# A change to a kernel

A Trainium2 kernel in raw Bass. Each change is traced through the code before it is run; then its result is given, and at the end why.

## The inputs

From the reference program:

~~~python
kernel_name = 'mk_flamingo_gated_d2_seqx_r4_d0e684'
~~~

The reference program's inputs, by name, type and shape:

~~~text
x: float32 [16, 100, 256]
ctx_1024: float32 [16, 361, 256]
g_xattn: float32 [2]
g_ffn: float32 [2]
L0_xattn_in_proj_weight: float32 [768, 256]
L0_xattn_in_proj_bias: float32 [768]
L0_xattn_out_proj_weight: float32 [256, 256]
L0_xattn_out_proj_bias: float32 [256]
L0_xattn_lambda_q1: float32 [8]
L0_xattn_lambda_k1: float32 [8]
L0_xattn_lambda_q2: float32 [8]
L0_xattn_lambda_k2: float32 [8]
L0_ffn_Wq: float32 [16, 16, 256]
L0_ffn_bq: float32 [16, 16]
L0_ffn_Wk: float32 [16, 16, 256]
L0_ffn_bk: float32 [16, 16]
L0_ffn_Wv: float32 [16, 16, 256]
L0_ffn_bv: float32 [16, 16]
L0_ffn_We: float32 [8, 256, 256]
L0_ffn_be: float32 [8, 256]
L0_ffn_Wsw: float32 [8, 256]
L0_ffn_bsw: float32 [8]
L0_ffn_gamma: float32 [256]
L0_ffn_beta: float32 [256]
L1_xattn_W: float32 [256, 512]
L1_xattn_b: float32 [256]
L1_ffn_Wr: float32 [256, 8]
L1_ffn_W1: float32 [8, 256, 384]
L1_ffn_W2: float32 [8, 384, 256]
L1_ffn_W3: float32 [8, 256, 384]
~~~

## The kernel

This version passes the check below. Parts that the changes do not touch are left out, as marked.

~~~python
from contextlib import ExitStack
import math
import concourse.bass as bass
from concourse import mybir
F32 = mybir.dt.float32
BF16 = mybir.dt.bfloat16
ALU = mybir.AluOpType
ACT = mybir.ActivationFunctionType
AX = mybir.AxisListType
B, T, D = 16, 100, 256
S = 361
H, HD = 16, 16
SUB = HD // 2
KC = D // 128
SC = 3
SP_ = SC * 128
SCALING = 1.0 / math.sqrt(SUB)
LAMBDA_INIT = 0.8 - 0.6 * math.exp(-0.3 * 0)
EPS = 1e-5
RING = 3
BRING = 4
K_PARTS = (0, 0, 0, 1, 1, 2)
Q_PARTS = (0, 1, 2, 0, 1, 0)
G = len(K_PARTS)
E = 8
CAP = int(1.2 * B * T / E)
# ... lines 27 to 29 left out
ROWS = 16 * G
def batch(off, i=None, stride=3):
    return (i, off, stride)
def later(n, d):
    return (n[0], n[1] + d, n[2])
def count(n, per, extra):
    return n[1] * per + extra if n[0] is None else n[0] * (n[2] * per) + (n[1] * per + extra)
def slot(n, ring=3):
    return n[1] % ring
# ... lines 39 to 41 left out
def uses_value(n, per, ring=None):
    return (uses(n, ring) + 1) * per
def exists(n, total=16):
    return n[0] is not None or 0 <= n[1] < total
def at(n, width=1):
    if n[0] is None:
        return slice(n[1] * width, n[1] * width + width)
    return bass.ds(n[0] * (n[2] * width) + n[1] * width, width)
def at_batch(tensor, n):
    return tensor[:, n[1], :] if n[0] is None else tensor[:, at(n), :].rearrange("p b d -> p (b d)")
def wait(eng, sem, value):
    if not isinstance(value, int) or value > 0:
        eng.wait_ge(sem, value)
def waits(eng, settled, *pairs):
    if all(isinstance(v, int) for _, v in pairs):
        for sem, value in pairs:
            wait(eng, sem, value)
        return
    values = [(sem, v if isinstance(v, int) else eng.snap(eng.to_reg(v))) for sem, v in pairs]
    eng.wait_ge(*settled)
    for sem, value in values:
        wait(eng, sem, value)
def schedule(eng, body, first, last, rolled=2, stride=3, turns=4):
    for n in range(first, rolled):
        body(batch(n, stride=stride))
    with eng.Fori(0, turns) as i:
        for u in range(stride):
            body(batch(rolled + u, i, stride))
    for n in range(rolled + stride * turns, last + 1):
        body(batch(n, stride=stride))
def cross_attention(nc, x, ctxT, w, X1, pooled, prefetch, prefetched, consts):
    with ExitStack() as ctx:
        sb = lambda name, shape, dt=F32: ctx.enter_context(nc.sbuf_tensor("a_" + name, shape, dt))
        ps = lambda name: ctx.enter_context(nc.psum_tensor("a_" + name, [128, 512], F32))
        sem = lambda name: nc.alloc_semaphore("a_" + name)
# ... lines 77 to 86 stand in the diff
        gate, tgate = sb("gate", [128, 1]), sb("tgate", [128, 1])
        coef = sb("coef", [128, 4, 4])
        xin = ring("xin", [T, D])
        ctxs = ring("ctx", [128, KC, S])
        Kst = ring("Kst", [ROWS + 2, H, SP_], BF16)
        Qst = ring("Qst", [ROWS + 2, H, 2 * T], BF16)
        V = ring("V", [128, SC, H, 32])
        mx = ring("mx", [T, 2 * H])
# ... lines 95 to 98 left out
        qf = sb("qf", [128, KC, 2, T])
# ... lines 100 to 102 left out
        mrow = [sb(f"mrow{a}", [H, 2, T], BF16) for a in range(2)]
        probs = [sb(f"probs{k}", [128, 4 * T]) for k in range(6)]
        O = sb("O", [128, 4, 2 * T])
# ... lines 106 to 115 stand in the diff
        kst_in = [sem(f"kst_in{s}") for s in range(RING)]
        qst_in = [sem(f"qst_in{s}") for s in range(RING)]
        mrow_in = [[sem(f"mrow_in{a}{s}") for s in range(RING)] for a in range(2)]
        ln_steps, rstd_ok, xn_ok = sem("ln_steps"), sem("rstd_ok"), sem("xn_ok")
        csum_ok = sem("csum_ok")
        qsplit, ksplit = sem("qsplit"), sem("ksplit")
        m_filled, m_reduced = sem("m_filled"), sem("m_reduced")
        e_filled, e_done = sem("e_filled"), sem("e_done")
        av_done, o_ok = sem("av_done"), sem("o_ok")
# ... lines 125 to 128 left out
        TURNS = [("f0", -1), ("f1", -1), ("p0", 2), ("p1", 2), ("p2", 2), ("f2", -1), ("p3", 2),
                 ("f3", -1), ("p4", 2), ("mA", 1), ("p5", 2), ("p6", 2), ("mB", 1)]
        NAMES = [u for u, _ in TURNS]
        filled = {u: sem("filled_" + u) for u in NAMES}
        taken = {u: sem("taken_" + u) for u in NAMES}
        bank = {u: pX[k % 2] for k, u in enumerate(NAMES)}
        def free_bank(eng, n, u):
            k = NAMES.index(u)
            before = [(n, *t) for t in TURNS[:k]][::-1] + [(later(n, -1), *t) for t in TURNS][::-1]
            for m, name, d in before:
# ... lines 139 to 159 stand in the diff
                nF, nM, nP, nL = later(n, -1), later(n, 1), later(n, 2), later(n, 3)
                if exists(nL):
                    load(nL)
                if exists(nF):
                    sp.dma_start(xres[slot(nF)][:], x[at(nF)]).then_inc(res_in[slot(nF)], 16)
# ... lines 165 to 171 left out
                if exists(nP):
                    waits(sp, loaded, (ksplit, count(nP, 4, 4)))
                    for g in range(G):
                        sp.dma_start(Kst[slot(nP)][16 * g:16 * g + 16, :, 0:S], kpart[:, K_PARTS[g]]).then_inc(kst_in[slot(nP)], 16)
                if exists(nM):
                    rows(nM, 1)
            def rows(n, a):
# ... lines 179 to 185 stand in the diff
                sp.dma_start(dst, src).then_inc(prefetched, 16)
            schedule(sp, body, 0, B, rolled=1)
            sp.wait_ge(part_ok, 2)
            sp.dma_start(pooled_dram, part[:]).then_inc(part_out, 16)
# ... lines 190 to 206 stand in the diff
                src = full[:].rearrange("p c s t -> p c (s t)") if full is qf else full[:]
                pool.tensor_copy(part[:, 0], src).then_inc(steps, 1)
                pool.wait_ge(steps, count(n, 4, 1))
                pool.tensor_tensor(rem[:], src, part[:, 0], ALU.subtract).then_inc(steps, 1)
                waits(pool, started, (steps, count(n, 4, 2)))
                pool.tensor_copy(part[:, 1], rem[:]).then_inc(steps, 1)
                pool.wait_ge(steps, count(n, 4, 3))
                pool.tensor_tensor(part[:, 2], rem[:], part[:, 1], ALU.subtract).then_inc(steps, 1)
            def body(n):
                nF, nP = later(n, -1), later(n, 2)
                if exists(nP):
# ... lines 218 to 223 stand in the diff
                    split(nP, qf, qrem, qpart, qsplit, taken["p1"], qst_in)
                    split(nP, kf, krem, kpart, ksplit, taken["p3"], kst_in)
            schedule(pool, body, -2, B)
        AT = dict(f0=0, f1=2, p0=3, p1=5, p2=7, f2=8, p3=9, f3=11, p4=12, mA=15, p5=16, p6=18, mB=24)
# ... lines 228 to 234 stand in the diff
                    return
                free_bank(pe, n, u)
# ... lines 237 to 271 left out
                elif u == "f3":
                    pe.wait_ge(taken["f2"], count(stage, 1, 1))
                    for c in range(KC):
                        mm = pe.matmul(X[0:T, 0:D], attnT[:, c, :], Wo[:, c, :], start=(c == 0), stop=(c == KC - 1))
# ... lines 276 to 281 stand in the diff
                for j in range(2):
                    h = 4 * q + 2 * half + j
                    mm = pe.matmul(pE[k % 2][:, 2 * T * j:2 * T * (j + 1)], Kst[slot(n)][:, h, 128 * c:128 * (c + 1)],
                                   Qst[slot(n)][:, h, :], start=True, stop=True)
                mm.then_inc(e_filled, 1)
            def m_tile(n, j):
# ... lines 288 to 305 stand in the diff
            def body(n):
                for k in range(24):
# ... lines 308 to 315 left out
                        if AT[u] == k:
                            use(n, u)
# ... lines 318 to 325 stand in the diff
                mm = pe.matmul(pM[0][0:B, 0:D], csum[:, c, :], W2[:, c, :], start=(c == 0), stop=(c == KC - 1))
# ... lines 327 to 333 stand in the diff
            dve.wait_ge(lam_exp, 1)
            dve.tensor_tensor(lam[:], lame[:, 1:2], lame[:, 0:1], ALU.subtract).then_inc(lam_ok, 1)
            dve.wait_ge(lam_ok, 1)
            dve.tensor_scalar(lam[:], lam[:], -LAMBDA_INIT, 1.0 - LAMBDA_INIT, ALU.add, ALU.mult).then_inc(lam_ok, 1)
            dve.memset(coef[:], 1.0 - LAMBDA_INIT).then_inc(coef_ok, 1)
            dve.wait_ge(lam_ok, 2)
            dve.wait_ge(coef_ok, 1)
            dve.tensor_scalar(coef[:, 1:4:2, :], coef[:, 1:4:2, :], 0.0, lam[:, 0:1], ALU.mult, ALU.add).then_inc(coef_ok, 1)
# ... lines 342 to 348 stand in the diff
                dve.bn_stats(stats[:], xin[s][:]).then_inc(ln_steps, 1)
                waits(dve, loaded, (ln_steps, count(n, 3, 1)))
# ... lines 351 to 357 left out
            def take(n, u):
# ... lines 359 to 363 left out
                if u == "p1":
                    wait(dve, qsplit, count(stage, 4, 0))
                    for s in range(2):
                        r = slice(64 * s, 64 * s + 64)
# ... lines 368 to 379 stand in the diff
                    if exists(m):
                        dve.wait_ge(mrow_in[a][slot(m)], uses_value(m, 32))
                    dve.tensor_scalar(mrow[a][:, 0, :], X[0:16, 0:T], -1.0, None, ALU.mult).then_inc(msplit[a], 1)
                    dve.wait_ge(msplit[a], count(stage, 1, 1))
                    dve.scalar_tensor_tensor(mrow[a][:, 1, :], X[0:16, 0:T], -1.0, mrow[a][:, 0, :], ALU.mult, ALU.subtract).then_inc(taken[u], 1)
# ... lines 385 to 396 left out
                elif u == "f3":
                    dve.wait_ge(resb_ok, count(stage, 1, 1))
                    dve.scalar_tensor_tensor(at_batch(X1, stage), X[0:T, 0:D], tgate[0:T, 0:1], xres[slot(stage)][:], ALU.mult, ALU.add).then_inc(taken[u], 1)
            def body(n):
                nM, nP = later(n, 1), later(n, 2)
# ... lines 402 to 421 stand in the diff
            dve.wait_ge(part_ok, 1)
# ... lines 423 to 428 stand in the diff
            act.wait_ge(weights_in, 16 * 7)
            def take(n, u):
                stage = later(n, dict(TURNS)[u])
# ... lines 432 to 435 left out
                if u == "p0":
                    wait(act, filled["p1"], count(stage, 1, 0))
                    act.activation(xnT[:].rearrange("p c t -> p (c t)"), X[:, 0:KC * T], ACT.Copy).then_inc(taken[u], 1)
                elif u in ("p2", "p3"):
                    m = int(u[1]) - 2
# ... lines 441 to 456 stand in the diff
                        if k >= 8 and k % 6 == 2:
                            sums_out(n, k // 6 - 1)
                        act.wait_ge(e_filled, count(n, 24, k + 1))
                        wait(act, av_done, count(n, 12, (k - 6) // 2 + 1))
# ... lines 461 to 479 stand in the diff
            for name, value in starts.items():
                pool.memset(c[name][:], value).then_inc(made, 1)
            pool.wait_ge(made, len(starts))
# ... lines 483 to 495 left out
            pool.tensor_copy(c["numbers"][:], whole[:]).then_inc(made, 1)
            pool.wait_ge(made, len(starts) + len(selects) + 2)
        @block.scalar
        def _(act):
            act.dma_start(c["tgates"][:], gates.partition_broadcast(128)).then_inc(gates_in, 16)
# ... lines 501 to 514 stand in the diff
    bslot = lambda n: slot(n, BRING)
    with ExitStack() as ctx:
        sb = lambda name, shape, dt=F32: ctx.enter_context(nc.sbuf_tensor("b_" + name, shape, dt))
        ps = lambda name: ctx.enter_context(nc.psum_tensor("b_" + name, [128, 512], F32))
        sem = lambda name: nc.alloc_semaphore("b_" + name)
        ring = lambda name, shape, dt=F32: [sb(f"{name}{s}", shape, dt) for s in range(BRING)]
        ident, identb, neg_half = consts["ident"], consts["identb"], consts["neg_half"]
        far_s, far_t = consts["far_s"], consts["far_t"]
        behind, floor = consts["behind"], consts["floor"]
        Wq, Wk, Wv, Wr, qkb, vb, rb = (W[n_] for n_ in ("wq", "wk", "wv", "wr", "qkb", "vb", "rb"))
        Kst = ring("Kst", [ROWS + 3, H, T], BF16)
        Qst = ring("Qst", [ROWS + 3, H, T], BF16)
        V = ring("V", [T, H, 32])
        mxr = ring("mxr", [T, H])
        mx = ring("mx", [T, H])
# ... lines 530 to 533 left out
        part = sb("part", [128, 3, 2 * KC, T], BF16)
        mrow, mrem = sb("mrow", [H, 3, T], BF16), sb("mrem", [H, T])
        probs = [sb(f"probs{k}", [T, 4 * T]) for k in range(4)]
        O = sb("O", [128, 4, T])
        expm = sb("expm", [T, H])
        later_sum, total = sb("later_sum", [T, H, HD + 1]), sb("total", [T, H, HD + 1])
# ... lines 540 to 546 stand in the diff
        ln_steps, rstd_ok, xn_ok = sem("ln_steps"), sem("rstd_ok"), sem("xn_ok")
        split_steps = sem("split_steps")
        m_filled, m_reduced, m_floored, m_steps = sem("m_filled"), sem("m_reduced"), sem("m_floored"), sem("m_steps")
        e_filled, e_done, av_done, o_ok = sem("e_filled"), sem("e_done"), sem("av_done"), sem("o_ok")
        expm_ok, f_steps, hid_kept = sem("expm_ok"), sem("f_steps"), sem("hid_kept")
        TURNS = [("f1", -1), ("f0", -1), ("p0", 3), ("p1", 3), ("mA", 1), ("f2", -1), ("p2", 3), ("f3", -1)]
        NAMES = [u for u, _ in TURNS]
        filled = {u: sem("filled_" + u) for u in NAMES}
        taken = {u: sem("taken_" + u) for u in NAMES}
        bank = {u: pX[k % 2] for k, u in enumerate(NAMES)}
        def free_bank(eng, n, u):
            k = NAMES.index(u)
            before = [(n, *t) for t in TURNS[:k]][::-1] + [(later(n, -1), *t) for t in TURNS][::-1]
            for m, name, d in before:
                if bank[name] is bank[u] and exists(later(m, d)):
                    wait(eng, taken[name], count(later(m, d), 1, 1))
                    return
        block = ctx.enter_context(nc.Block())
# ... lines 565 to 570 stand in the diff
                    waits(sp, loaded, (m_steps, count(nM, 3, 3)))
                    for r in range(3):
                        sp.dma_start(Qst[bslot(nM)][ROWS + r:ROWS + r + 1, :, :], mrow[:, r, :]).then_inc(mrow_in[bslot(nM)], 16)
                if exists(nP):
                    waits(sp, loaded, (e_filled, count(nP, 4, 4 * (1 - BRING))), (split_steps, count(nP, 4, 4)))
                    for g in range(G):
                        sp.dma_start(Qst[bslot(nP)][16 * g:16 * g + 16, :, :], part[:, Q_PARTS[g], 0:KC]).then_inc(qst_in[bslot(nP)], 16)
                        sp.dma_start(Kst[bslot(nP)][16 * g:16 * g + 16, :, :], part[:, K_PARTS[g], KC:2 * KC]).then_inc(kst_in[bslot(nP)], 16)
# ... lines 579 to 585 stand in the diff
                    pool.wait_ge(consts_ok, k)
                pool.memset(out, value).then_inc(consts_ok, 1)
            started = (consts_ok, len(inits))
            pool.wait_ge(*started)
            def body(n):
                nF, nP = later(n, -1), later(n, 3)
                if exists(nP):
                    pool.wait_ge(ln_steps, count(nP, 3, 3))
                    pool.tensor_tensor(rstd[:], ve[:], neg_half[0:T, :], ALU.pow).then_inc(rstd_ok, 1)
                if exists(nF):
                    waits(pool, started, (f_steps, count(nF, 4, 4)))
                    pool.tensor_copy(at_batch(HID, nF), hid[:]).then_inc(hid_kept, 1)
                if exists(nP):
                    for k in range(2):
                        pool.wait_ge(split_steps, count(nP, 4, 2 * k + 1))
                        out = part[:, 2] if k else rem[:]
                        pool.tensor_tensor(out, rem[:] if k else qk[:], part[:, k], ALU.subtract).then_inc(split_steps, 1)
            schedule(pool, body, -3, B, **run)
# ... lines 604 to 610 stand in the diff
                    return
                free_bank(pe, n, u)
# ... lines 613 to 645 left out
            def m_tile(n, k):
                if k == 0:
                    pe.wait_ge(qst_in[bslot(n)], uses_value(n, 16 * G))
                    pe.wait_ge(kst_in[bslot(n)], uses_value(n, 16 * G))
                wait(pe, m_reduced, count(n, 4, k - 1))
                pe.matmul(pM[k % 2][0:T, 0:4 * T], identb[0:T, 0:T], far_s[:], start=True, stop=True)
                for j in range(4):
                    mm = pe.matmul(pM[k % 2][0:T, T * j:T * (j + 1)], Qst[bslot(n)][0:ROWS, 4 * k + j, :],
# ... lines 654 to 659 stand in the diff
                pe.matmul(pE[k % 2][0:T, 0:4 * T], identb[0:T, 0:T], far_t[:], start=True, stop=True)
                for j in range(4):
# ... lines 662 to 674 left out
            def body(n):
                for step in ("m0 m1 f1 f0 m2 m3 p0 e0 p1 mA e1 f2 a0 p2 e2 a1 f3 e3 a2 a3").split():
                    k = int(step[1]) if step != "mA" else None
                    if step in NAMES:
                        use(n, step)
                    elif step[0] == "m":
                        if exists(later(n, 1)):
                            m_tile(later(n, 1), k)
                    elif exists(n):
                        (e_tile if step[0] == "e" else av)(n, k)
            schedule(pe, body, -3, B, **run)
        @block.vector
# ... lines 687 to 693 stand in the diff
                dve.bn_aggr(mv[:], stats[:]).then_inc(ln_steps, 1)
                dve.wait_ge(ln_steps, count(n, 3, 2))
# ... lines 696 to 744 left out
            def body(n):
                nM, nP = later(n, 1), later(n, 3)
# ... lines 747 to 770 left out
        def _(act):
# ... lines 772 to 793 left out
            def body(n):
                nF, nP = later(n, -1), later(n, 3)
# ... lines 796 to 833 left out
def running_count(dve, link, totals, bufs):
    a, b = bufs
    link(dve.memset(a[:, 0:1, :], 0.0))
    link(dve.tensor_copy(a[:, 1:B, :], totals[:, 0:B - 1, :]))
    for d in (1, 2, 4, 8):
# ... lines 839 to 845 stand in the diff
        ps = lambda name: ctx.enter_context(nc.psum_tensor("r_" + name, [128, 512], F32))
        sem = lambda name: nc.alloc_semaphore("r_" + name)
# ... lines 848 to 866 left out
        block = ctx.enter_context(nc.Block())
        @block.sync
        def _(sp):
            sp.dma_start(We[:], w["we"]).then_inc(we_in, 16)
            sp.dma_start(be[:].rearrange("p e d -> p (e d)"), w["be"].partition_broadcast(128)).then_inc(we_in, 16)
            sp.wait_ge(sent, 16 * B)
            ready = (sent, 16 * B)
            def body(n):
                nL = later(n, 2)
                if exists(nL, BLOCKS):
                    waits(sp, ready, (turned, count(nL, 1, -3)))
                    sp.dma_start(xs[slot(nL, 4)][:], table[at(nL, HALF), :]).then_inc(xs_in[slot(nL, 4)], 16)
                if exists(n, BLOCKS):
                    waits(sp, ready, (ys_ok, count(n, 1, 1)))
                    sp.dma_start(done_table[at(n, HALF), :], ys[slot(n, 2)][:]).then_inc(y_out[slot(n, 2)], 16)
            schedule(sp, body, **run)
            for h in range(2):
                sp.wait_ge(y_out[h], 16 * E)
        @block.scalar
        def _(act):
            act.wait_ge(diff_ok, 1)
            act.activation(expd[:], diff[:], ACT.Exp).then_inc(exp_ok, 1)
            def body(n):
                nL = later(n, 1)
                if exists(nL, BLOCKS):
                    act.wait_ge(turned, count(nL, 1, 1))
                    wait(act, y_ok, count(nL, 1, -1))
                    act.activation(xT[slot(nL, 2)][:].rearrange("p c t -> p (c t)"), pT[slot(nL, 2)][:, 0:KC * HALF], ACT.Copy).then_inc(xT_ok, 1)
            schedule(act, body, **run)
        @block.tensor
        def _(pe):
# ... lines 898 to 921 left out
        def _(dve):
# ... lines 923 to 952 left out
            def body(n):
                if exists(n, BLOCKS):
                    dve.wait_ge(y_ok, count(n, 1, 1))
                    m = later(n, -2)
                    if exists(m, BLOCKS):
                        dve.wait_ge(y_out[slot(m, 2)], uses_value(m, 16, 2))
                    e = uses(n, 2)
                    dve.tensor_tensor(ys[slot(n, 2)][:], pY[slot(n, 2)][0:HALF, 0:D],
                                      be[0:HALF].rearrange("p e f -> p (e f)")[:, bass.ds(e * D, D)], ALU.add).then_inc(ys_ok, 1)
            schedule(dve, body, **run)
# ... lines 963 to 969 stand in the diff
def middle(nc, W, X, EMB, HID, RL, weight_kept, pooled_dram, done_table, from_row, consts):
    with ExitStack() as ctx:
        sb = lambda name, shape, dt=F32: ctx.enter_context(nc.sbuf_tensor("m_" + name, shape, dt))
        ps = lambda name: ctx.enter_context(nc.psum_tensor("m_" + name, [128, 512], F32))
        sem = lambda name: nc.alloc_semaphore("m_" + name)
        pair = lambda make, name, *shape: [make(f"{name}{h}", *shape) for h in range(2)]
        tg, neg_half, ident = consts["tgates"], consts["neg_half"], consts["ident"]
# ... lines 977 to 987 left out
        STEPS = dict(A=4, B=5, D=4)
# ... lines 989 to 992 left out
        block = ctx.enter_context(nc.Block())
# ... lines 994 to 997 left out
        def _(sp):
            sp.dma_start(pooled[:].rearrange("p b d -> p (b d)"), pooled_dram.rearrange("b d -> (b d)").partition_broadcast(T)).then_inc(part_in, 16)
        @block.gpsimd
        def _(pool):
# ... lines 1002 to 1054 left out
            def body(n):
                turn(n, "C")
                turn(n, "R")
                multiply(n, "C")
                multiply(n, "R")
# ... lines 1060 to 1071 left out
            def body(n):
                turned_rows(n, "C")
                turned_rows(n, "R")
                m = at_stage(n, "R")
                if m:
                    waits(act, ready, (xn_ok["R"], count(m, 1, 1)))
                    act.activation(at_batch(EMB, m), xn["R"][slot(m, 2)][:], ACT.Copy).then_inc(kept, 1)
# ... lines 1079 to 1110 left out
                    step(m, "B", 1, lambda: dve.scalar_tensor_tensor(at_batch(X, m), temp[s][:], rstd["A"][s][:, 0:1], at_batch(X, m), ALU.mult, ALU.add))
# ... lines 1112 to 1153 left out
def second_mixture(nc, w, Ws, X, EMB, HID, RL, table, done_table, out, consts):
    U32, I32 = mybir.dt.uint32, mybir.dt.int32
    W13, W2s, ws_in, ws_value = Ws
    with ExitStack() as ctx:
        sb = lambda name, shape, dt=F32: ctx.enter_context(nc.sbuf_tensor("t_" + name, shape, dt))
        ps = lambda name: ctx.enter_context(nc.psum_tensor("t_" + name, [128, 512], F32))
        sem = lambda name: nc.alloc_semaphore("t_" + name)
# ... lines 1161 to 1165 left out
        work, masked, both, rank = (sb(n_, [T, B, E]) for n_ in ("work", "masked", "both", "rank"))
# ... lines 1167 to 1174 left out
        rows = [sb(f"rows{k}", [T, B], U32) for k in range(2)]
# ... lines 1176 to 1183 left out
        sent, summed, out_done = sem("sent"), sem("summed"), sem("out_done")
# ... lines 1185 to 1190 left out
        block = ctx.enter_context(nc.Block())
# ... lines 1192 to 1195 left out
            def body(n):
                nL, nY = later(n, 2), later(n, -1)
                if exists(nL, NB):
                    waits(sp, ready, (turned, count(nL, 1, -3)))
                    sp.dma_start(xs[slot(nL, 4)][:], table[at(nL, 128), :]).then_inc(xs_in[slot(nL, 4)], 16)
                if exists(nY, NB):
                    waits(sp, ready, (ys_ok, count(nY, 1, 1)))
                    sp.dma_start(done_table[at(nY, 128), :], ys[slot(nY, 2)][:]).then_inc(y_out[slot(nY, 2)], 16)
# ... lines 1204 to 1209 left out
        def _(pool):
            pool.wait_ge(rows_ok, 2)
            for b in range(B):
                for k in range(2):
                    pool.indirect_dma_start(table, bass.IndirectOffsetOnAxis(ap=rows[k][:, b:b + 1], axis=0), EMB[:, b, :], None,
                                            bounds_check=NB * 128 - 1, oob_is_err=False).then_inc(sent, 16)
            pool.wait_ge(sent, 16 * 2 * B)
            for h in range(2):
                pool.wait_ge(y_out[h], 16 * NB // 2)
            for b in range(B):
                for k, to in enumerate((HID, EMB)):
                    pool.indirect_dma_start(to[:, b, :], None, done_table, bass.IndirectOffsetOnAxis(ap=rows[k][:, b:b + 1], axis=0)).then_inc(got[b // 4], 16)
# ... lines 1222 to 1289 left out
        def _(dve):
# ... lines 1291 to 1329 left out
            def body(n):
# ... lines 1331 to 1337 left out
                if exists(nY, NB):
                    s, m = slot(nY, 2), later(nY, -2)
                    pairs = [(y_ok, count(nY, 1, 1))]
# ... lines 1341 to 1351 left out
def build(nc, a, out):
    with ExitStack() as ctx:
        sb = lambda name, shape, dt=F32: ctx.enter_context(nc.sbuf_tensor(name, shape, dt))
        dram = lambda name, shape: nc.dram_tensor(name, shape, F32, kind="Internal").ap()
        table0, done0 = dram("table0", [E * CAP, D]), dram("done0", [E * CAP, D])
        table1, done1 = dram("table1", [E1_BLOCKS * 128, D]), dram("done1", [E1_BLOCKS * 128, D])
        pooled_dram = dram("pooled_context", [B, D])
        X, EMB, HID = sb("X", [T, B, D]), sb("EMB", [T, B, D]), sb("HID", [T, B, D])
        RL, weight_kept = sb("RL", [T, B, E]), sb("weight_kept", [T, B])
        from_row = sb("from_row", [T, B], mybir.dt.uint32)
        W = {name: sb(name, shape) for name, shape in dict(
            b_wq=[128, KC, D], b_wk=[128, KC, D], b_wv=[128, KC, D], b_wr=[128, KC, E], b_qkb=[128, 2 * KC], b_vb=[128, D],
# ... lines 1364 to 1371 stand in the diff
            cross_attention(nc, a["x"], a["ctxT"], group("a_"), X, (W["m_w2"], W["m_b1"], pooled_dram), prefetch, prefetched, consts)
        W13, W2s = sb("W13", [128, E, 2, KC, HID2]), sb("W2s", [128, E, HID2 // 128, D])
        ws_in = nc.alloc_semaphore("ws_in")
        with nc.Block() as block:
            @block.sync
            def _(sp):
                sp.dma_start(W13[:], a["w13"]).then_inc(ws_in, 16)
# ... lines 1379 to 1385 stand in the diff
    import numpy as np
    i = {k: np.asarray(v) for k, v in inputs.items()}
# ... lines 1388 to 1390 left out
    def columns(v):
        return np.ascontiguousarray(v.reshape(-1, 128).T)
    win, bin_ = i["L0_xattn_in_proj_weight"], i["L0_xattn_in_proj_bias"]
    flat = lambda k: i["L0_ffn_" + k].reshape(D, D)
    W = i["L1_xattn_W"]
    up = np.stack([i["L1_ffn_W1"], i["L1_ffn_W3"]], axis=1)
    out = {
        "x": i["x"], "ctxT": i["ctx_1024"].reshape(B, S, KC, 128).transpose(0, 3, 2, 1),
# ... lines 1399 to 1406 stand in the diff
        "r_we": i["L0_ffn_We"].reshape(E, D, KC, 128).transpose(3, 0, 2, 1), "r_be": i["L0_ffn_be"].reshape(E * D),
        "m_w1": chunks(W[:, 0:D].T), "m_w2": chunks(W[:, D:].T), "m_wr2": chunks(i["L1_ffn_Wr"]), "m_b1": i["L1_xattn_b"],
# ... lines 1409 to 1423 left out
~~~

## The check

Each version is built for the chip and then run in the instruction-level simulator with its race detector on. The run must end, and the outputs must be finite and agree with the reference within bounds. A version can fail by a data race, a semaphore race, a deadlock, NaN or inf, wrong values, a read of memory that it has not written, or a refusal by the build. The simulator fills memory that was never written with NaN and refuses most reads of bytes that still belong to an earlier tile.

## Change 1, to the kernel above

~~~diff
--- before.py
+++ after.py
@@ -77,10 +77,12 @@
         ring = lambda name, shape, dt=F32: [sb(f"{name}{s}", shape, dt) for s in range(RING)]
         ident, neg_half = consts["ident"], consts["neg_half"]
         W2, b1, pooled_dram = pooled
+        summed = sb("summed", [128, S])
         csum, part = sb("csum", [128, KC, B]), sb("part", [B, D])
         Wq, Wk, Wv, Wo = (sb(n_, [128, KC, D]) for n_ in ("Wq", "Wk", "Wv", "Wo"))
         qb, kb = sb("qb", [128, KC]), sb("kb", [128, KC])
-        vb, ob = sb("vb", [128, D]), sb("ob", [128, D])
+        vb, ob = sb("vb", [128, KC]), sb("ob", [128, D])
+        vbs, both = sb("vbs", [128, KC, T]), sb("both", [128, 1])
         lamv = sb("lamv", [128, 4, SUB])
         lamp = sb("lamp", [128, 2, SUB])
         lamd, lame, lam = sb("lamd", [128, 2]), sb("lame", [128, 2]), sb("lam", [128, 1])
@@ -106,10 +108,12 @@
         rec, rc = sb("rec", [T, 2, 4, 4]), sb("rc", [T, 2, 4, 4])
         numer = sb("numer", [T, 2, 4, 4, HD])
         attn, attnT = sb("attn", [T, D]), sb("attnT", [128, KC, T])
-        pM, pE, pA, pX = ([ps(f"p{c}{s}") for s in range(2)] for c in "MEAX")
+        pM, pE, pX = ([ps(f"p{c}{s}") for s in range(k)] for c, k in (("M", 3), ("E", 2), ("X", 2)))
+        pA = ps("pA")
         weights_in, gates_in, consts_ok = sem("weights_in"), sem("gates_in"), sem("consts_ok")
         lam_prod, lam_dot, lam_exp, lam_ok, coef_ok = (sem(n_) for n_ in ("lam_prod", "lam_dot", "lam_exp", "lam_ok", "coef_ok"))
-        tgate_ok, ob_ok = sem("tgate_ok"), sem("ob_ok")
+        tgate_ok, vbs_ok, bias_ps, ob_ok = (sem(n_) for n_ in ("tgate_ok", "vbs_ok", "bias_ps", "ob_ok"))
+        ones_in, v_init = sem("ones_in"), sem("v_init")
         x_in = [sem(f"x_in{s}") for s in range(RING)]
         ctx_in = [sem(f"ctx_in{s}") for s in range(RING)]
         res_in = [sem(f"res_in{s}") for s in range(RING)]
@@ -139,21 +143,26 @@
                 if bank[name] is bank[u] and exists(later(m, d)):
                     wait(eng, taken[name], count(later(m, d), 1, 1))
                     return
+        def m_bank(n, j):
+            return (32 * n[1] + j) % 3
         block = ctx.enter_context(nc.Block())
         @block.sync
         def _(sp):
             loaded = (weights_in, 16 * 7)
-            for dst, name in ((Wq, "wq"), (Wk, "wk"), (Wv, "wv"), (Wo, "wo"), (qb, "qb"), (kb, "kb")):
+            sp.dma_start(xin[0][:], x[0:1]).then_inc(x_in[0], 16)
+            for dst, name in ((Wq, "wq"), (qb, "qb"), (Wk, "wk"), (kb, "kb")):
                 sp.dma_start(dst[:], w[name]).then_inc(weights_in, 16)
-            sp.dma_start(vb[:], w["vb"].partition_broadcast(128)).then_inc(weights_in, 16)
-            sp.dma_start(ob[:], w["ob"].partition_broadcast(128)).then_inc(gates_in, 16)
-            for k in range(4):
-                sp.dma_start(lamv[:, k, :], w["lam"][k].partition_broadcast(128)).then_inc(gates_in, 16)
-            sp.dma_start(gate[:], w["gate"].partition_broadcast(128)).then_inc(gates_in, 16)
+            sp.dma_start(ctxs[0][:], ctxT[0:1]).then_inc(ctx_in[0], 16)
+            for dst, name in ((Wv, "wv"), (Wo, "wo"), (vb, "vb")):
+                sp.dma_start(dst[:], w[name]).then_inc(weights_in, 16)
+            sp.wait_ge(consts["made"], consts["made_value"])
+            sp.wait_ge(consts_ok, RING)
+            for s in range(RING):
+                sp.dma_start(Kst[s][ROWS:ROWS + 2, :, 0:S], consts["onesb"][0:2 * H, :]).then_inc(ones_in, 16)
             def load(n):
                 waits(sp, loaded, (xn_ok, count(n, 1, 1 - RING)))
                 waits(sp, loaded, (filled["p6"], count(n, 1, 1 - RING)))
-                waits(sp, loaded, (csum_ok, count(n, 1, 1 - RING)))
+                waits(sp, loaded, (csum_ok, count(n, 2, 2 * (1 - RING))))
                 sp.dma_start(xin[slot(n)][:], x[at(n)]).then_inc(x_in[slot(n)], 16)
                 sp.dma_start(ctxs[slot(n)][:], ctxT[at(n)]).then_inc(ctx_in[slot(n)], 16)
             def body(n):
@@ -179,7 +188,6 @@
                 waits(sp, loaded, (taken["m" + "AB"[a]], count(n, 1, 1)))
                 for r in range(2):
                     sp.dma_start(Qst[slot(n)][ROWS + r:ROWS + r + 1, 8 * a:8 * a + 8, :], mrow[a][:, r, :]).then_inc(mrow_in[a][slot(n)], 16)
-            load(batch(0))
             for n in (-2, -1):
                 body(batch(n))
             for dst, src in prefetch:
@@ -190,17 +198,10 @@
             sp.wait_ge(part_out, 16)
         @block.gpsimd
         def _(pool):
-            zeros = [Kst[s][:, :, S:SP_] for s in range(RING)] + [V[s][:] for s in range(RING)] + [qf[:]]
-            ones = [Kst[s][ROWS:ROWS + 2, :, 0:S] for s in range(RING)]
-            ones += [V[s][0:r, c, :, HD:HD + 1] for s in range(RING) for c, r in enumerate((128, 128, S - 256))]
-            for k, part in enumerate(zeros + ones):
-                if k:
-                    pool.wait_ge(consts_ok, k)
-                pool.memset(part, 0.0 if k < len(zeros) else 1.0).then_inc(consts_ok, 1)
-            started = (tgate_ok, 1)
+            for s in range(RING):
+                pool.memset(Kst[s][:, :, S:SP_], 0.0).then_inc(consts_ok, 1)
+            started = (consts_ok, RING)
             pool.wait_ge(*started)
-            pool.tensor_scalar(ob[:], ob[:], tgate[:, 0:1], None, ALU.mult).then_inc(ob_ok, 1)
-            pool.wait_ge(ob_ok, 1)
             def split(n, full, rem, part, steps, ready, sent):
                 m = later(n, -1)
                 waits(pool, started, (ready, count(n, 1, 1)), *([(sent[slot(m)], uses_value(m, 16 * G))] if exists(m) else []))
@@ -218,6 +219,8 @@
                     pool.wait_ge(ln_steps, count(nP, 3, 3))
                     pool.tensor_tensor(rstd[:], ve[:], neg_half[0:T, :], ALU.pow).then_inc(rstd_ok, 1)
                 if exists(nF):
+                    if nF[0] is None and nF[1] == 0:
+                        pool.wait_ge(ob_ok, 2)
                     pool.wait_ge(res_in[slot(nF)], uses_value(nF, 16))
                     pool.tensor_tensor(xres[slot(nF)][:], xres[slot(nF)][:], ob[0:T, :], ALU.add).then_inc(resb_ok, 1)
                 if exists(nP):
@@ -228,7 +231,6 @@
         @block.tensor
         def _(pe):
             pe.wait_ge(weights_in, 16 * 7)
-            pe.wait_ge(consts_ok, 19)
             def use(n, u):
                 stage = later(n, dict(TURNS)[u])
                 if not exists(stage):
@@ -276,6 +278,10 @@
                 mm.then_inc(filled[u], 1)
             def e_tile(n, k):
                 q, c, half = k // 6, k % 6 // 2, k % 2
+                if n[0] is None and n[1] == k == 0:
+                    pe.wait_ge(consts_ok, RING)
+                    pe.wait_ge(ones_in, 16 * RING)
+                    pe.wait_ge(ob_ok, 1)
                 if k in (0, 12):
                     pe.wait_ge(mrow_in[k // 12][slot(n)], uses_value(n, 32))
                 wait(pe, e_done, count(n, 24, k - 1))
@@ -288,18 +294,20 @@
                 if j == 0:
                     pe.wait_ge(qst_in[slot(n)], uses_value(n, 16 * G))
                     pe.wait_ge(kst_in[slot(n)], uses_value(n, 16 * G))
-                wait(pe, m_reduced, count(n, 32, j - 1))
-                pe.matmul(pM[j % 2][0:T, 0:S], Qst[slot(n)][0:ROWS, j // 2, T * (j % 2):T * (j % 2 + 1)],
+                wait(pe, m_reduced, count(n, 32, j - 2))
+                pe.matmul(pM[m_bank(n, j)][0:T, 0:S], Qst[slot(n)][0:ROWS, j // 2, T * (j % 2):T * (j % 2 + 1)],
                           Kst[slot(n)][0:ROWS, j // 2, 0:S], start=True, stop=True).then_inc(m_filled, 1)
             def av(n, g):
                 q, c = g // 3, g % 3
                 if g == 0:
                     pe.wait_ge(taken["p6"], count(n, 1, 1))
+                    if n[0] is None and n[1] == 0:
+                        pe.wait_ge(v_init, 6)
                 if c == 0:
-                    wait(pe, o_ok, count(n, 4, q - 1))
+                    wait(pe, o_ok, count(n, 4, q))
                 pe.wait_ge(e_done, count(n, 24, 2 * g + 2))
                 for j in range(4):
-                    mm = pe.matmul(pA[q % 2][32 * j:32 * j + 32, 0:2 * T], V[slot(n)][:, c, 4 * q + j, :],
+                    mm = pe.matmul(pA[32 * j:32 * j + 32, 0:2 * T], V[slot(n)][:, c, 4 * q + j, :],
                                    probs[(2 * g + j // 2) % 6][:, 2 * T * (j % 2):2 * T * (j % 2 + 1)],
                                    start=(c == 0), stop=(c == SC - 1))
                 mm.then_inc(av_done, 1)
@@ -318,8 +326,13 @@
                 if exists(n):
                     av(n, 11)
                 use(n, "mB")
-            schedule(pe, body, -2, B)
-            pe.wait_ge(csum_ok, B)
+            body(batch(-2))
+            pe.wait_ge(vbs_ok, 1)
+            for c in range(KC):
+                mm = pe.matmul(pE[0][0:T, 0:D], vbs[:, c, :], Wo[:, c, :], start=(c == 0), stop=(c == KC - 1))
+            mm.then_inc(bias_ps, 1)
+            schedule(pe, body, -1, B)
+            pe.wait_ge(csum_ok, 2 * B)
             pe.wait_ge(prefetched, 16 * len(prefetch))
             pe.wait_ge(m_reduced, 32 * B)
             for c in range(KC):
@@ -327,7 +340,14 @@
             mm.then_inc(part_ps, 1)
         @block.vector
         def _(dve):
-            dve.wait_ge(gates_in, 16 * 6)
+            for s in range(RING):
+                dve.memset(V[s][:], 0.0).then_inc(v_init, 1)
+            dve.wait_ge(v_init, RING)
+            for s in range(RING):
+                dve.memset(V[s][:, 0:2, :, HD:HD + 1], 1.0).then_inc(v_init, 1)
+                dve.memset(V[s][0:S - 256, 2, :, HD:HD + 1], 1.0)
+            dve.memset(qf[:], 0.0)
+            dve.wait_ge(gates_in, 16 * 3)
             dve.tensor_tensor(lamp[:], lamv[:, 0:4:2, :], lamv[:, 1:4:2, :], ALU.mult).then_inc(lam_prod, 1)
             dve.wait_ge(lam_prod, 1)
             dve.tensor_reduce(lamd[:], lamp[:], AX.X, ALU.add).then_inc(lam_dot, 1)
@@ -342,7 +362,9 @@
             dve.wait_ge(coef_ok, 2)
             loaded = (weights_in, 16 * 7)
             dve.wait_ge(*loaded)
-            dve.wait_ge(consts_ok, 19)
+            dve.tensor_scalar(both[:], lam[:], 1.0 - LAMBDA_INIT, None, ALU.add).then_inc(coef_ok, 1)
+            dve.wait_ge(coef_ok, 3)
+            dve.tensor_scalar(vbs[:], vb[:].unsqueeze(2).broadcast_to([128, KC, T]), both[:, 0:1], None, ALU.mult).then_inc(vbs_ok, 1)
             def norm(n):
                 s = slot(n)
                 dve.wait_ge(x_in[s], uses_value(n, 16))
@@ -368,12 +390,6 @@
                         ins = dve.tensor_tensor(qf[r, :, s, :], X[r, 0:2 * T].rearrange("p (c t) -> p c t", c=KC),
                                                 qb[r, :].unsqueeze(2).broadcast_to([64, KC, T]), ALU.add)
                     ins.then_inc(taken[u], 1)
-                elif u in ("p4", "p5", "p6"):
-                    k = int(u[1]) - 4
-                    r = min(128, S - 128 * k)
-                    wait(dve, av_done, count(stage, 12, 12 * (1 - RING)))
-                    dve.tensor_tensor(V[slot(stage)][0:r, k, :, 0:HD], X[0:r, 0:D].rearrange("p (h d) -> p h d", h=H),
-                                      vb[0:r, :].rearrange("p (h d) -> p h d", h=H), ALU.add).then_inc(taken[u], 1)
                 elif u in ("mA", "mB"):
                     a = "AB".index(u[1])
                     m = later(stage, -1)
@@ -402,20 +418,23 @@
                 if exists(nP):
                     norm(nP)
                 for k in range(25):
-                    for u in ("f0", "f1", "p1", "f3", "p4", "mA", "p5", "p6", "mB"):
+                    for u in ("f0", "f1", "p1", "f3", "mA", "mB"):
                         if AT[u] == k - 1:
                             take(n, u)
                     if k == 1 and exists(nP):
                         norm_end(nP)
-                    if k == 10 and exists(nP):
-                        dve.wait_ge(ctx_in[slot(nP)], uses_value(nP, 16))
-                        dve.tensor_reduce(csum[:, :, at(nP)], ctxs[slot(nP)][:], AX.X, ALU.add).then_inc(csum_ok, 1)
                     if k < 24 and exists(nM):
                         for j in range(4 * k // 3, 4 * (k + 1) // 3):
                             dve.wait_ge(m_filled, count(nM, 32, j + 1))
-                            dve.tensor_reduce(mx[slot(nM)][:, j:j + 1], pM[j % 2][0:T, 0:S], AX.X, ALU.max).then_inc(m_reduced, 1)
+                            dve.tensor_reduce(mx[slot(nM)][:, j:j + 1], pM[m_bank(nM, j)][0:T, 0:S], AX.X, ALU.max).then_inc(m_reduced, 1)
                 take(n, "mB")
-            schedule(dve, body, -2, B)
+            body(batch(-2))
+            dve.wait_ge(bias_ps, 1)
+            dve.tensor_tensor(ob[0:T], ob[0:T], pE[0][0:T, 0:D], ALU.add).then_inc(ob_ok, 1)
+            dve.wait_ge(ob_ok, 1)
+            dve.wait_ge(tgate_ok, 1)
+            dve.tensor_scalar(ob[0:T], ob[0:T], tgate[0:T, 0:1], None, ALU.mult).then_inc(ob_ok, 1)
+            schedule(dve, body, -1, B)
             dve.wait_ge(part_ps, 1)
             dve.wait_ge(prefetched, 16 * len(prefetch))
             dve.scalar_tensor_tensor(part[:], pM[0][0:B, 0:D], 1.0 / S, b1[0:B, :], ALU.mult, ALU.add).then_inc(part_ok, 1)
@@ -423,6 +442,9 @@
             dve.tensor_scalar(part[:], part[:], consts["tgates"][0:B, 1:2], None, ALU.mult).then_inc(part_ok, 1)
         @block.scalar
         def _(act):
+            act.dma_start(lamv[:].rearrange("p k d -> p (k d)"), w["lam"].partition_broadcast(128)).then_inc(gates_in, 16)
+            act.dma_start(gate[:], w["gate"].partition_broadcast(128)).then_inc(gates_in, 16)
+            act.dma_start(ob[:], w["ob"].partition_broadcast(128)).then_inc(gates_in, 16)
             act.wait_ge(lam_dot, 1)
             act.activation(lame[:], lamd[:], ACT.Exp).then_inc(lam_exp, 1)
             act.activation(tgate[:], gate[:], ACT.Tanh).then_inc(tgate_ok, 1)
@@ -441,16 +463,28 @@
                     wait(act, ksplit, count(stage, 4, 0))
                     ins = act.activation(kf[:, m, :], X[:, 0:S], ACT.Identity, bias=kb[:, m:m + 1])
                     ins.then_inc(taken[u], 1)
+                elif u in ("p4", "p5", "p6"):
+                    k = int(u[1]) - 4
+                    r = min(128, S - 128 * k)
+                    wait(act, av_done, count(stage, 12, 12 * (1 - RING)))
+                    if stage[0] is None and stage[1] < RING:
+                        act.wait_ge(v_init, RING)
+                    act.activation(V[slot(stage)][0:r, k, :, 0:HD], X[0:r, 0:D].rearrange("p (h d) -> p h d", h=H), ACT.Copy).then_inc(taken[u], 1)
                 elif u == "f2":
                     wait(act, filled["f3"], count(stage, 1, 0))
                     act.activation(attnT[:].rearrange("p c t -> p (c t)"), X[:, 0:KC * T], ACT.Copy).then_inc(taken[u], 1)
+            started = (tgate_ok, 1)
+            def sum_context(n):
+                for c in range(KC):
+                    waits(act, started, (ctx_in[slot(n)], uses_value(n, 16)), (csum_ok, count(n, 2, c)))
+                    act.activation(summed[:], ctxs[slot(n)][:, c, :], ACT.Copy, accum_out=csum[:, c, at(n)]).then_inc(csum_ok, 1)
             def sums_out(n, q):
                 act.wait_ge(av_done, count(n, 12, 3 * q + 3))
                 wait(act, filled["f0" if q < 2 else "f1"], count(n, 1, 0))
-                act.activation(O[:, q, :], pA[q % 2][:, 0:2 * T], ACT.Copy).then_inc(o_ok, 1)
+                act.activation(O[:, q, :], pA[:, 0:2 * T], ACT.Copy).then_inc(o_ok, 1)
             def body(n):
                 for k in range(24):
-                    for u in ("p0", "p2", "p3", "f2"):
+                    for u in ("p0", "p2", "p3", "f2", "p4", "p5", "p6"):
                         if AT[u] == k - 1:
                             take(n, u)
                     if exists(n):
@@ -461,19 +495,30 @@
                         act.activation(probs[k % 6][:], pE[k % 2][:, 0:4 * T], ACT.Exp, scale=SCALING).then_inc(e_done, 1)
                 if exists(n):
                     sums_out(n, 3)
+                if exists(later(n, 2)):
+                    sum_context(later(n, 2))
             schedule(act, body, -2, B)
-def constants(nc, ctx, gates, tables):
+            act.wait_ge(csum_ok, 2 * B)
+def zeroed(tables, zero):
+    pairs = []
+    for table in tables:
+        rows = table.rearrange("(p k) d -> p (k d)", p=128)
+        for a in range(0, rows.shape[1], zero.shape[1]):
+            b = min(a + zero.shape[1], rows.shape[1])
+            pairs.append((rows[:, a:b], zero[:, 0:b - a]))
+    return pairs
+def constants(nc, ctx, gates):
     sb = lambda name, shape, dt=F32: ctx.enter_context(nc.sbuf_tensor("c_" + name, shape, dt))
     made = nc.alloc_semaphore("c_made")
-    c = dict(ident=sb("ident", [128, 128]), identb=sb("identb", [128, 128], BF16), neg_half=sb("neg_half", [128, 1]),
+    c = dict(onesb=sb("onesb", [3 * H, S], BF16), ident=sb("ident", [128, 128]), identb=sb("identb", [128, 128], BF16), neg_half=sb("neg_half", [128, 1]),
              far_s=sb("far_s", [T, 4 * T], BF16), far_t=sb("far_t", [T, 4 * T], BF16), behind=sb("behind", [T, T]),
              before=sb("before", [T, T]), ones=sb("ones", [T, T]), floor=sb("floor", [128, 1]),
              numbers=sb("numbers", [T, E1_BLOCKS]), zero=sb("zero", [128, 1024]), tgates=sb("tgates", [128, 4]))
     whole = sb("whole", [T, E1_BLOCKS], mybir.dt.int32)
+    starts = dict(ident=0.0, identb=0.0, neg_half=-0.5, far_s=0.0, far_t=0.0, behind=1.0, before=1.0, ones=1.0, floor=0.0, zero=0.0, onesb=1.0)
     gates_in, gates_ok = nc.alloc_semaphore("c_gates_in"), nc.alloc_semaphore("c_gates_ok")
-    c["tables_zero"] = nc.alloc_semaphore("c_tables_zero")
+    c["made"], c["made_value"] = made, len(starts)
     FAR = -1.0e30
-    starts = dict(ident=0.0, identb=0.0, neg_half=-0.5, far_s=0.0, far_t=0.0, behind=1.0, before=1.0, ones=1.0, floor=0.0, zero=0.0)
     with nc.Block() as block:
         @block.gpsimd
         def _(pool):
@@ -501,14 +546,6 @@
             act.wait_ge(gates_in, 16)
             act.activation(c["tgates"][:], c["tgates"][:], ACT.Tanh).then_inc(gates_ok, 1)
             act.wait_ge(gates_ok, 1)
-        @block.sync
-        def _(sp):
-            sp.wait_ge(made, len(starts))
-            for table in tables:
-                rows = table.rearrange("(p k) d -> p (k d)", p=128)
-                for a in range(0, rows.shape[1], 1024):
-                    b = min(a + 1024, rows.shape[1])
-                    sp.dma_start(rows[:, a:b], c["zero"][:, 0:b - a]).then_inc(c["tables_zero"], 16)
     return c
 def self_attention(nc, W, X1, EMB, HID, RL, consts):
     run = dict(rolled=2, stride=BRING, turns=2)
@@ -540,7 +577,7 @@
         rec = sb("rec", [T, H])
         hid, hidT = sb("hid", [T, D]), sb("hidT", [128, KC, T])
         pM, pE, pA, pX = ([ps(f"p{c}{s}") for s in range(2)] for c in "MEAX")
-        consts_ok = sem("consts_ok")
+        consts_ok, ones_in = sem("consts_ok"), sem("ones_in")
         qst_in = [sem(f"qst_in{s}") for s in range(BRING)]
         kst_in = [sem(f"kst_in{s}") for s in range(BRING)]
         mrow_in = [sem(f"mrow_in{s}") for s in range(BRING)]
@@ -565,6 +602,8 @@
         @block.sync
         def _(sp):
             loaded = (W["in"], W["in_value"])
+            for s in range(BRING):
+                sp.dma_start(Kst[s][ROWS:ROWS + 3, :, :], consts["onesb"][:, 0:T]).then_inc(ones_in, 16)
             def body(n):
                 nM, nP = later(n, 1), later(n, 3)
                 if exists(nM):
@@ -579,7 +618,7 @@
             schedule(sp, body, -3, B, **run)
         @block.gpsimd
         def _(pool):
-            inits = [(Kst[s][ROWS:ROWS + 3, :, :], 1.0) for s in range(BRING)] + [(V[s][:], 0.0) for s in range(BRING)]
+            inits = [(V[s][:], 0.0) for s in range(BRING)]
             inits += [(V[s][:, :, HD:HD + 1], 1.0) for s in range(BRING)]
             for k, (out, value) in enumerate(inits):
                 if k:
@@ -604,7 +643,7 @@
         @block.tensor
         def _(pe):
             pe.wait_ge(W["in"], W["in_value"])
-            pe.wait_ge(consts_ok, 3 * BRING)
+            pe.wait_ge(consts_ok, 2 * BRING)
             def use(n, u):
                 stage = later(n, dict(TURNS)[u])
                 if not exists(stage):
@@ -654,6 +693,8 @@
                                    Kst[bslot(n)][0:ROWS, 4 * k + j, :], start=False, stop=True, skip_group_check=True)
                 mm.then_inc(m_filled, 1)
             def e_tile(n, k):
+                if n[0] is None and n[1] == k == 0:
+                    pe.wait_ge(ones_in, 16 * BRING)
                 if k == 0:
                     pe.wait_ge(mrow_in[bslot(n)], uses_value(n, 48))
                 wait(pe, e_done, count(n, 4, k - 1))
@@ -687,7 +728,7 @@
         def _(dve):
             loaded = (W["in"], W["in_value"])
             dve.wait_ge(*loaded)
-            dve.wait_ge(consts_ok, 3 * BRING)
+            dve.wait_ge(consts_ok, 2 * BRING)
             def norm(n):
                 dve.bn_stats(stats[:], at_batch(X1, n)).then_inc(ln_steps, 1)
                 waits(dve, loaded, (ln_steps, count(n, 3, 1)))
@@ -839,7 +880,7 @@
         link(dve.tensor_copy(b[:, 0:d, :], a[:, 0:d, :]))
         link(dve.tensor_tensor(b[:, d:B, :], a[:, d:B, :], a[:, 0:B - d, :], ALU.add))
         a, b = b, a
-def first_mixture(nc, w, EMB, HID, RL, table, done_table, weight_kept, from_row, consts):
+def first_mixture(nc, w, EMB, HID, RL, table, done_table, weight_kept, from_row, tables_zero, consts):
     U32 = mybir.dt.uint32
     with ExitStack() as ctx:
         sb = lambda name, shape, dt=F32: ctx.enter_context(nc.sbuf_tensor("r_" + name, shape, dt))
@@ -963,7 +1004,7 @@
         @block.gpsimd
         def _(pool):
             pool.wait_ge(rows_ok, 1)
-            pool.wait_ge(consts["tables_zero"], consts["tables_zero_value"])
+            pool.wait_ge(*tables_zero)
             for b in range(B):
                 pool.indirect_dma_start(table, bass.IndirectOffsetOnAxis(ap=to_row[:, b:b + 1], axis=0), HID[:, b, :], None,
                                         bounds_check=E * CAP - 1, oob_is_err=False).then_inc(sent, 16)
@@ -1364,8 +1405,8 @@
             b_rb=[128, E], m_w1=[128, KC, D], m_w2=[128, KC, D], m_wr2=[128, KC, E], m_b1=[128, D], m_gamma=[128, D], m_beta=[128, D]).items()}
         prefetch = [(t[:], a[name] if len(a[name].shape) > 1 else a[name].partition_broadcast(128)) for name, t in W.items()]
         prefetched = nc.alloc_semaphore("prefetched")
-        consts = constants(nc, ctx, a["gates"], (table0, table1))
-        consts["tables_zero_value"] = 16 * (4 + 8)
+        consts = constants(nc, ctx, a["gates"])
+        prefetch += zeroed((table0, table1), consts["zero"])
         group = lambda prefix, of=a: {k[len(prefix):]: v for k, v in of.items() if k.startswith(prefix)}
         loaded = {"in": prefetched, "in_value": 16 * len(prefetch)}
         with nc.cleanup_on_exit():
@@ -1379,7 +1420,7 @@
                 sp.dma_start(W2s[:], a["w2s"]).then_inc(ws_in, 16)
         with nc.cleanup_on_exit():
             self_attention(nc, dict(group("b_", W), **loaded), X, EMB, HID, RL, consts)
-        first_mixture(nc, group("r_"), EMB, HID, RL, table0, done0, weight_kept, from_row, consts)
+        first_mixture(nc, group("r_"), EMB, HID, RL, table0, done0, weight_kept, from_row, (prefetched, 16 * len(prefetch)), consts)
         middle(nc, dict(group("m_", W), **loaded), X, EMB, HID, RL, weight_kept, pooled_dram, done0, from_row, consts)
         second_mixture(nc, None, (W13, W2s, ws_in, 32), X, EMB, HID, RL, table1, done1, out, consts)
 def arrays_of(inputs):
@@ -1399,8 +1440,8 @@
         "gates": np.concatenate([i["g_xattn"], i["g_ffn"]]),
         "a_wq": chunks(win[0:D][order].T), "a_wk": chunks(win[D:2 * D][order].T), "a_wv": chunks(win[2 * D:].T),
         "a_wo": chunks(i["L0_xattn_out_proj_weight"].T), "a_qb": columns(bin_[0:D][order]), "a_kb": columns(bin_[D:2 * D][order]),
-        "a_vb": bin_[2 * D:], "a_ob": i["L0_xattn_out_proj_bias"], "a_gate": i["g_xattn"][0:1],
-        "a_lam": np.stack([i["L0_xattn_lambda_" + k] for k in ("q1", "k1", "q2", "k2")]),
+        "a_vb": columns(bin_[2 * D:]), "a_ob": i["L0_xattn_out_proj_bias"], "a_gate": i["g_xattn"][0:1],
+        "a_lam": np.stack([i["L0_xattn_lambda_" + k] for k in ("q1", "k1", "q2", "k2")]).reshape(-1),
         "b_wq": chunks(flat("Wq")[order].T), "b_wk": chunks(flat("Wk")[order].T), "b_wv": chunks(flat("Wv").T),
         "b_wr": chunks(i["L0_ffn_Wsw"].T), "b_qkb": columns(np.concatenate([i["L0_ffn_bq"].reshape(D)[order], i["L0_ffn_bk"].reshape(D)[order]])),
         "b_vb": i["L0_ffn_bv"].reshape(D), "b_rb": i["L0_ffn_bsw"],
~~~

### Trace

1. The hunks, in order.
- Buffers: new `summed`, `vbs` [128,KC,T], `both`; `vb` becomes [128,KC].
- PSUM: three `pM`, two `pE`, two `pX`, one `pA`. New semaphores `vbs_ok`, `bias_ps`, `ones_in`, `v_init`.
- `m_bank`; SP loads reordered, batch 0 loaded by hand, the ones rows of `Kst` come by DMA from `onesb`; `csum_ok` counts two per batch.
- Pool keeps only the `Kst` tail memsets and gains an `ob_ok` wait.
- PE: the wait on 19 is replaced by first-trip waits, `pM` rotates by 3, single `pA`, bias matmul into `pE[0]`.
- DVE: memsets of `V` and `qf`, `both`, `vbs`, the `ob` update; the V takes and `csum` leave.
- ACT: three DMAs, the V takes, `sum_context`.
- `constants`: `onesb`; table zeroing moves into `prefetch`.
- `self_attention`: ones rows by DMA, `consts_ok` 2*BRING.
- `first_mixture` waits on `prefetched`; host layouts of `a_vb`, `a_lam`.

2. PSUM: 3+2+2+1 = 8 banks of [128,512] fp32, which is all eight. SBUF gains 1444 + 800 + 4 + 722 bytes and `vb` drops from 1024 to 8; the total cannot be formed.

3. DMA counts. `weights_in`: wq, qb, wk, kb, wv, wo, vb = 7, matching `16 * 7`. `gates_in`: three ACT DMAs, matching `16 * 3`. ACT's Tanh of `gate` follows `lam_dot`, which DVE raises after that wait. `onesb[0:32, :]` holds 32×361 elements, as does the destination 2×16×361; in `self_attention` 48×100 equals 3×16×100. `self_attention` inits: 4+4 = 8 = `2 * BRING`.

4. `m_bank`. Batch number is 3i + n[1], so dropping i leaves 32·n mod 3 unchanged. Tile t = 32n+j uses bank t mod 3 and last shared it with t−3. The wait `count(n, 32, j - 2)` = t−2 means tiles 0..t−3 are reduced. Tile 0,1,2 wait on nothing, tile 3 on 1, tile 511 on 509. The final `pM[0]` matmul waits on 512. Sound.

5. Single `pA`. `av` with c=0 waits `o_ok` ≥ 4n+q, so every earlier `sums_out` finished. Does this deadlock? ACT issues `sums_out(n, q-1)` at k = 6q+2, needing `av_done` ≥ 12n+3q, before `Exp` k=6q+2. PE's av(3q) needs `e_done` 6q+2 and that copy; the copy depends only on av(3q−1). `e_tile` 6q+4 needs `e_done` 6q+3, which follows the copy on ACT, and the copy needs av(3q−1) to be issued earlier on PE. The placement of `av` in `body` is left out; that ACT order is unchanged by the diff. No cycle shows in the printed lines.

6. Bias in `pE[0]`. PE runs `body(-2)`, waits `vbs_ok` 1 (raised by DVE before its `body(-2)`), and accumulates with `start=(c == 0)`. DVE reads after `bias_ps` 1 and raises `ob_ok` 1; the first `e_tile` waits on it. Pool waits `ob_ok` 2 at nF = 0, which arises in body 1, outside the roll (`rolled=2`). `schedule(pe, body, -1, B)` runs −1, 0, 1 unrolled, so the `n[0] is None` tests fire. PE `body(-2)` ends with `use(n, "mB")` at stage −1, which returns. Ordered.

7. Bias arithmetic. `lam` = (e1−e0−λ0)(1−λ0); `both` adds (1−λ0), the sum of the two coefficients in `coef`. Each normalised softmax row sums to one, so the value bias contributes `both`·vb, then Wo, added to `ob`, scaled by `tgate`. The combining lines f0/f1 are left out; the printed coefficients agree with this.

8. `csum`. `sum_context(n)` chunk c waits `csum_ok` ≥ 2n+c, chaining the writes of `summed`. `load(n)` waits 2n−4: batch 3 reuses slot 0 after count 2, both sums of batch 0. The last batch ends at 32 = `2 * B`. ACT body −2 sums batch 0, body 13 batch 15. `load(3)` is in SP body 0, which only needs ACT body −2. The Trainium skill does not say whether the accumulator starts at zero for each `accum_out`; this stays open.

9. `v_init`, counted by hand. DVE issues three zero memsets with increments (values 1, 2, 3), then `dve.wait_ge(v_init, RING)`. The second loop gives, per slot, `memset(V[s][:, 0:2, :, HD:HD + 1], 1.0).then_inc(v_init, 1)` followed by `memset(V[s][0:S - 256, 2, :, HD:HD + 1], 1.0)` with no increment. The value 6 comes from slot 2's first memset. After it come slot 2's chunk-2 memset and `dve.memset(qf[:], 0.0)`, neither signalling.

10. Does `pe.wait_ge(v_init, 6)` cover what `av` reads? For batch 0, `V[0][:, 2, ...]` was written before the instructions raising 5 and 6. `V[2]` chunk 2 is first read by av at batch 2, far later: PE has by then waited on `vbs_ok` and many `m_reduced` values, all raised by later DVE instructions. The Trainium skill, page PSUM — Partial Sum Buffer, states that the VectorE queue is strict FIFO and that engine-attached increments fire on completion. The order rests on a later DVE completion covering an earlier one; no increment sits on the write itself.

11. ACT V takes wait `v_init` ≥ 3 for stages 0..2 and write columns 0:16; the ones memsets write column 16, disjoint bytes. The `av_done` wait is the one DVE carried. ACT order: p4, p5, p6 at k = 13, 17, 19, after p2, p3, f2 at 8, 10, 9, following PE's positions 12, 16, 18. For bank reuse, mA waits on the take of p3 or p4's neighbours through `free_bank`, which uses `taken` whichever engine raises it. Rows 105..127 of chunk 2 stay zero, and the `Kst` tail is covered by `consts_ok` at the first `e_tile`.

12. `qf`. The removed waits `consts_ok` 19 covered Pool's zeroing of `qf`. Now DVE zeroes it, with no increment and no wait naming it. The p1 take writes `qf[r, :, s, :]`: rows 0:64 with s=0, rows 64:128 with s=1, a same-engine write over the memset. Pool's `split` reads all of `qf` after `taken["p1"]`, including the two blocks only the memset wrote. Between memset and take DVE waits on its own later increments: `lam_prod`, `lam_ok`, `coef_ok` 3, each raised by an instruction issued after the memset. The Trainium skill, page VectorE: DVE Perf Modes, warns that a same-engine read-after-write on DVE is unsafe without a semaphore, and measures that one intervening instruction or a semaphore removes that hazard; here, for a write over a write, more than ten intervene, with waits.

13. Table zeroing. `zero` is memset in the `constants` block, and SP waits `made` ≥ 11 before anything later. `prefetch +=` precedes `loaded`, so every `16 * len(prefetch)` counts the 12 extra DMAs. `table1` is scattered after `middle`, itself behind `prefetched`.

14. Weighing. Counts, banks and waits agree on every trip run above, and no fault certain on every schedule was found. The riskiest new accesses are the reads of `qf` and of `V` chunk 2 after unsignalled memsets, closed by `dve.wait_ge(lam_prod, 1)` and the later DVE waits, then `taken["p1"]` and `vbs_ok`. A data race report there is the leading alternative, then the accumulator question of step 8. The forecast is a pass.

Verdict before the run: it passes the check (chance of passing: 57 in 100).

### Result

The version passed the check.

## Why change 1 passed

A near version failed with a data race:

~~~text
RaceCondition: Single-core race (core 0)
WRITE(a_Kst0) without proper synchronization with prior op WRITE(a_Kst0) which is Pool instruction #26, but this WRITE is only synchronized with Pool instructions through #25. The current op is SDMA packets on HWDGE queue of SP (qSPDynamicHW) engines 0,1 (#9 on engine 0).
The two writes touch different bytes of one aligned 4-byte SBUF block, which the hardware read-modify-writes as a unit.
Prior Instruction I-478 :  PL Memset out=[dt.bfloat16@a_Kst0_set+361:[[6144, 98], [384, 16], [1, 23]]] mode=Const constant=0  update:S[a_consts_ok]++1
[cut]
~~~

From that version to this one:

~~~diff
--- before.py
+++ after.py
@@ -110,6 +110,5 @@
         attn, attnT = sb("attn", [T, D]), sb("attnT", [128, KC, T])
         pM, pE, pX = ([ps(f"p{c}{s}") for s in range(k)] for c, k in (("M", 3), ("E", 2), ("X", 2)))
-        halves = ps("pA")[:].rearrange("p (s t) -> p s t", s=2)
-        pA = [halves[:, s, 0:2 * T] for s in range(2)]
+        pA = ps("pA")
         weights_in, gates_in, consts_ok = sem("weights_in"), sem("gates_in"), sem("consts_ok")
         lam_prod, lam_dot, lam_exp, lam_ok, coef_ok = (sem(n_) for n_ in ("lam_prod", "lam_dot", "lam_exp", "lam_ok", "coef_ok"))
@@ -158,4 +157,5 @@
                 sp.dma_start(dst[:], w[name]).then_inc(weights_in, 16)
             sp.wait_ge(consts["made"], consts["made_value"])
+            sp.wait_ge(consts_ok, RING)
             for s in range(RING):
                 sp.dma_start(Kst[s][ROWS:ROWS + 2, :, 0:S], consts["onesb"][0:2 * H, :]).then_inc(ones_in, 16)
@@ -305,8 +305,8 @@
                         pe.wait_ge(v_init, 6)
                 if c == 0:
-                    wait(pe, o_ok, count(n, 4, q - 1))
+                    wait(pe, o_ok, count(n, 4, q))
                 pe.wait_ge(e_done, count(n, 24, 2 * g + 2))
                 for j in range(4):
-                    mm = pe.matmul(pA[q % 2][32 * j:32 * j + 32, :], V[slot(n)][:, c, 4 * q + j, :],
+                    mm = pe.matmul(pA[32 * j:32 * j + 32, 0:2 * T], V[slot(n)][:, c, 4 * q + j, :],
                                    probs[(2 * g + j // 2) % 6][:, 2 * T * (j % 2):2 * T * (j % 2 + 1)],
                                    start=(c == 0), stop=(c == SC - 1))
@@ -482,5 +482,5 @@
                 act.wait_ge(av_done, count(n, 12, 3 * q + 3))
                 wait(act, filled["f0" if q < 2 else "f1"], count(n, 1, 0))
-                act.activation(O[:, q, :], pA[q % 2], ACT.Copy).then_inc(o_ok, 1)
+                act.activation(O[:, q, :], pA[:, 0:2 * T], ACT.Copy).then_inc(o_ok, 1)
             def body(n):
                 for k in range(24):
~~~

The narrowest place is the boundary inside `Kst`. `S = 361` is odd and `Kst` is bf16, so column 360 (bytes 720–721) and column 361 (bytes 722–723) share one aligned 4-byte word in every head. Pool's `memset(Kst[s][:, :, S:SP_], 0.0)` writes column 361 on all 98 partitions. The new DMA from `onesb` writes column 360 on partitions 96 and 97. `sp.wait_ge(consts_ok, RING)` holds that DMA until all three memsets complete.

The near version lacks this wait. Its message names the memset (I-478, offset 361, 23 columns) and an SP write on engines 0,1, which is the two-partition ones DMA (the other SP writes to `Kst` span 16 partitions and wait on `ksplit`), synchronized with Pool only through #25 while the memset is #26.

The Trainium skill, page SBUF — State Buffer, measures DMAs into SBUF writing exactly the intended bytes. The chip case is not run.

Before the change, Pool wrote both regions, chained by `pool.wait_ge(consts_ok, k)`. The `kpart` DMAs touch the same word but wait on `ksplit`, which Pool raises after `pool.wait_ge(*started)`.

The trace in hindsight. The forecast was right, but the trace never examined the ones DMA against the tail memset, nor `sp.wait_ge(consts_ok, RING)`; step 14 ranked other risks first. Steps 4–6, 8 and 9 carried it. Step 8, "only needs ACT body −2", is false: `load(3)` also waits `xn_ok` ≥ 1 and `filled["p6"]` ≥ 1. Step 5, "the copy depends only on av(3q−1)", is false: `sums_out` also waits on `filled["f0"]` or `filled["f1"]`. Step 11, "waits on the take of p3", is false: mA uses `pX[1]`, p3 `pX[0]`; mA waits `taken["f3"]` in steady trips. Steps 5, 7 and 12 rested on left-out lines. The pass settles, in the simulator only, the `accum_out` start, the bias folding and the unsignalled `qf` and `V` memsets.

To carry over. When one of two engine initialisations of a bf16 SBUF tensor moves to a DMA, check whether the two regions meet at an odd column. If they share a 4-byte word, find the wait between the engine's write and the DMA's, even though the elements are disjoint.
